# A change to a kernel

A Trainium2 kernel in raw Bass. Each change is traced through the code before it is run; then its result is given, and at the end why.

## The inputs

From the reference program:

~~~python
kernel_name = 'mk_audio_tower_d1_tok_audfeat2048_r4_dbf379'
~~~

The reference program's inputs, by name, type and shape:

~~~text
x: float32 [64, 125, 64]
L0_tok_W: float32 [1024, 512]
L0_tok_b: float32 [512]
L0_tok_g1: float32 [1024]
L0_tok_b1: float32 [1024]
L0_tok_g2: float32 [512]
L0_tok_b2: float32 [512]
L0_attn_W_Q: float32 [16, 128, 512]
L0_attn_W_K: float32 [16, 128, 512]
L0_attn_W_V: float32 [16, 128, 512]
L0_attn_W_O: float32 [16, 512, 128]
L0_ffn_weight: float32 [512, 512]
L0_ffn_weight_scale: float32 []
L0_ffn_bias: float32 [512]
~~~

## The kernel

This version passes the check below. Parts that the changes do not touch are left out, as marked.

~~~python
import math
from contextlib import ExitStack
import concourse.bass as bass
from concourse import mybir
ALU = mybir.AluOpType
ACT = mybir.ActivationFunctionType
AX = mybir.AxisListType
F32 = mybir.dt.float32
F32R = mybir.dt.float32r
BF16 = mybir.dt.bfloat16
I32 = mybir.dt.int32
BATCH, PATCHES = 64, 7
ROWS = BATCH * PATCHES
IN_DIM = 1024
D = 512
WARM_START, WARM_STATS, WARM_RSTD, WARM_SCALE = 14, 2, 3, 3
HEADS, E = 16, 128
TILES = 4
KD_ALL, KD_HALF = D // 128, D // 256
TR = ROWS // TILES
KIN = IN_DIM // 128
PIECES = ((0, 0, KD_HALF), (0, KD_HALF, KD_ALL)) + tuple((t, 0, KD_ALL) for t in range(1, TILES))
RESULTS = tuple((t, slice(0, D)) for t in range(TILES - 1)) + ((TILES - 1, slice(0, D // 2)),
                                                               (TILES - 1, slice(D // 2, D)))
B_LO = 32
TOKW_PIECES = ((0, 2), (2, 4), (4, 6), (6, 8))
KD = D // 128
QKV = 3 * KD * E
WCOLS = QKV + D
SCALE = 1.0 / math.sqrt(E)
LN_EPS, NORM_EPS = 1e-6, 1e-5
ROOTS = {0: LN_EPS, 1: LN_EPS, 2: LN_EPS, 3: LN_EPS, TILES: LN_EPS, 2 * TILES + 1: NORM_EPS, TILES + 2: LN_EPS,
# ... lines 33 to 35 left out
QUANTUM_MIN = 1.5 * 2.0 ** (20 - 6)
NEWTON_SCALE = 2.0 ** 26
NEWTON_STEPS = (3.0, 12.0, 768.0)
RSQRT_SEED = float(0x5F3759DF - 2 ** 31)
def audio_tower(nc, patches, tok_w, heads_w, ffn_w, tok_g1, tok_b1, tok_b, tok_g2, tok_b2,
                ffn_scale, ffn_bias, mask, ident, out):
    with ExitStack() as ctx:
        def sb(name, shape, dt=F32):
            return ctx.enter_context(nc.sbuf_tensor(name, shape, dt))
        def sem(name):
            return ctx.enter_context(nc.semaphore(name))
# ... lines 47 to 60 left out
        h_sb = sb("h_sb", [TR, TILES, D])
        hn_sb = sb("hn_sb", [TR, TILES, D])
        ht_hi = sb("ht_hi", [128, KD, ROWS], F32R)
        ht_lo = sb("ht_lo", [128, KD, ROWS], F32R)
# ... lines 65 to 71 left out
        v_t = sb("v_t", [128, ROWS])
# ... lines 73 to 91 left out
        NCOL = 4 * TILES
        LAST = 3 * TILES
        stats = sb("stats", [TR, NCOL, 2, 6])
        moments = sb("moments", [TR, NCOL, 2])
        vscaled = sb("vscaled", [TR, NCOL])
        newton = sb("newton", [TR, NCOL])
        rstd = sb("rstd", [TR, NCOL])
        nmr = sb("nmr", [TR, NCOL])
        eps_4 = sb("eps_4", [TR, len(ROOTS)])
# ... lines 101 to 109 left out
        bank = [ctx.enter_context(nc.psum_tensor(f"bank{i}", [128, 512], F32)) for i in range(4)]
        acc = [ctx.enter_context(nc.psum_tensor(f"acc{t}", [128, D], F32)) for t in range(TILES)]
# ... lines 112 to 120 left out
        tokw_landed = [sem(f"tokw_landed{i}") for i in range(len(TOKW_PIECES))]
        raw_landed = [sem(f"raw_landed{s}") for s in range(2)]
        ffnw_landed = sem("ffnw_landed")
        out_stored = sem("out_stored")
        dve_step = sem("dve_step")
        eps_ok = sem("eps_ok")
        variance_ok = sem("variance_ok")
        root_ok = sem("root_ok")
        x_scaled = sem("x_scaled")
        x0_half_normed = sem("x0_half_normed")
        x_normed = sem("x_normed")
        xt_ps = sem("xt_ps")
        xt_ok = sem("xt_ok")
        tok_ps = sem("tok_ps")
        h_ok = sem("h_ok")
        hn_scaled = sem("hn_scaled")
        hn_ok = sem("hn_ok")
        ht_ps = sem("ht_ps")
        ht_hi_ok = sem("ht_hi_ok")
        ht_lo_ok = sem("ht_lo_ok")
        qkvw_hi_ok = sem("qkvw_hi_ok")
        qkvw_lo_ok = sem("qkvw_lo_ok")
        outw_hi_ok = sem("outw_hi_ok")
        outw_lo_ok = sem("outw_lo_ok")
        q_ps, k_ps, v_ps = sem("q_ps"), sem("k_ps"), sem("v_ps")
        q_ok, k_ok, vt_ok = sem("q_ok"), sem("k_ok"), sem("vt_ok")
        s_ps = sem("s_ps")
        s_read = sem("s_read")
        shifted = sem("shifted")
        exp_ok = sem("exp_ok")
        prob_ok = sem("prob_ok")
        pt_ps, pt_ok = sem("pt_ps"), sem("pt_ok")
        vn_ps, vn_ok = sem("vn_ps"), sem("vn_ok")
        z_ps, z_hi_ok, z_lo_ok = sem("z_ps"), sem("z_hi_ok"), sem("z_lo_ok")
        o_ps = sem("o_ps")
        turned_ok = sem("turned_ok")
        softmax_step = sem("softmax_step")
# ... lines 158 to 181 left out
        y_ok = sem("y_ok")
        ht_bank = (bank[0], bank[1], bank[3], bank[3])
        block = ctx.enter_context(nc.Block())
        def all_rows(z):
            return z[:].rearrange("p t r -> p (t r)")
        def flat_ffnw(w):
            return w[:].rearrange("p k n -> p (k n)")
        def loop_heads(eng, step):
            with eng.Fori(0, (HEADS - 2) // 2) as i:
                step(i * 2 + 1, i, 1)
                step(i * 2 + 2, i + 1, 0)
        @block.sync
        def _(sp):
            def load(dst, src, landed):
                sp.dma_start(dst, src).then_inc(landed, 16)
            def load_tokw(i):
                a, b = TOKW_PIECES[i]
                load(tokw_raw[:, a:b, :], tok_w[:, a:b, :], tokw_landed[i])
            for c, landed in ((slice(0, 512), x_landed[0]), (slice(512, IN_DIM), x0_rest_landed)):
                load(x_in[:, 0, c], patches[0][:, c], landed)
            load(ident_sb[:], ident, ident_landed)
# ... lines 203 to 222 left out
            def load_head(h, _, s):
                sp.wait_ge(outw_hi_ok, h)
                sp.wait_ge(outw_lo_ok, h)
                sp.dma_start(raw[:, 1 - s, :], heads_w[h + 1]).then_inc(raw_landed[1 - s], 16)
            loop_heads(sp, load_head)
            for i, (t, c) in enumerate(RESULTS):
                sp.wait_ge(y_ok, i + 1)
                sp.dma_start(out[t][:, c], h_sb[:, t, c]).then_inc(out_stored, 16)
            sp.wait_ge(out_stored, 16 * len(RESULTS))
        @block.tensor
        def _(pe):
            def split_product(ps, hi, lo, whi, wlo, first, last):
                nc.tensor.matmul(ps, hi, whi, start=first, stop=False, skip_group_check=True)
                nc.tensor.matmul(ps, hi, wlo, start=False, stop=False, skip_group_check=True)
                return nc.tensor.matmul(ps, lo, whi, start=False, stop=last, skip_group_check=True)
            def keep_warm(n, ps):
                for _ in range(n):
                    nc.tensor.matmul(ps[0:TR, 0:TR], ones_sb[:], ones_sb[:], start=True, stop=True,
                                     skip_group_check=True)
            def patch_transposes(t):
                if t == 0:
                    pe.wait_ge(ident_landed, 16)
                    pe.wait_ge(x0_half_normed, 1)
                else:
                    pe.wait_ge(x_normed, t + 1)
                if t >= 2:
                    pe.wait_ge(xt_ok, KIN * (t - 1))
                for k in range(KIN):
                    if t == 0 and k == KIN // 2:
                        pe.wait_ge(x_normed, 1)
                    b = 2 * (t % 2) + k // 4
                    mm = nc.tensor.transpose(bank[b][:, k % 4 * TR:(k % 4 + 1) * TR],
                                             x_in[:, t, k * 128:(k + 1) * 128], ident_sb[0:TR, 0:TR])
                    if k % 4 == 3:
                        mm.then_inc(xt_ps, 1)
            def embed(t, half, within=None):
                for k in range(half * KIN // 2, (half + 1) * KIN // 2):
                    for i, (first_chunk, _) in enumerate(TOKW_PIECES):
                        if t == 0 and k == first_chunk:
                            pe.wait_ge(tokw_landed[i], 16)
                    pe.wait_ge(xt_ok, KIN * t + k + 1)
                    nc.tensor.matmul(acc[t][0:TR, :], xt[:, t % 2, k * TR:(k + 1) * TR], tokw_raw[:, k, :],
                                     start=(k == 0), stop=False, skip_group_check=True)
                    if k == KIN - 2 and within is not None:
                        within()
                if half == 1:
                    if t == 0:
                        pe.wait_ge(tok_b_lo_ok, 1)
                    nc.tensor.matmul(acc[t][0:TR, :], ones_r[:], tok_b_split[:], start=False, stop=True,
                                     skip_group_check=True).then_inc(tok_ps, 1)
            def stream_transposes(t):
                pe.wait_ge(hn_ok, t + 1)
                if t <= 1:
                    pe.wait_ge(xt_ok, KIN * (TILES - 1))
                if t == 2:
                    pe.wait_ge(xt_ok, KIN * TILES)
                for k in range(KD):
                    last = nc.tensor.transpose(ht_bank[t][:, k * TR:(k + 1) * TR],
                                               hn_sb[:, t, k * 128:(k + 1) * 128], ident_sb[0:TR, 0:TR])
                last.then_inc(ht_ps, 1)
            def residual_transpose(c, t):
                pe.wait_ge(h_ok, max(c, t) + 1)
                nc.tensor.matmul(acc[c][:, t * TR:(t + 1) * TR], h_sb[:, t, c * 128:(c + 1) * 128],
                                 ident_sb[0:TR, 0:TR], start=(t == 0), stop=False, is_transpose=True,
                                 skip_group_check=True)
            def residual_turn(t, c):
                return nc.tensor.matmul(acc[t][0:TR, c * 128:(c + 1) * 128], turned[:, c, t * TR:(t + 1) * TR],
                                        ident_sb[:], start=(c == 0), stop=False, is_transpose=True,
                                        skip_group_check=True)
            pe.wait_ge(ones_ok, 2)
            keep_warm(WARM_START, acc[TILES - 1])
            patch_transposes(0)
            for t in range(TILES):
                embed(t, 0)
                if t == 0:
                    embed(t, 1, within=lambda: patch_transposes(1))
                    continue
                if t + 1 < TILES:
                    patch_transposes(t + 1)
                else:
                    stream_transposes(1)
                embed(t, 1)
# ... lines 305 to 307 left out
            for c in range(TILES - 1):
                for t in range(TILES - 1):
                    residual_transpose(c, t)
            def project(which, ps, s, done=None, rows=slice(0, ROWS), chunks=range(KD)):
                for k in chunks:
                    wh, wl = qkvw_hi[s][:, which, k, :], qkvw_lo[s][:, which, k, :]
                    last = split_product(ps[:, rows], wh, wl, ht_hi[:, k, rows], ht_lo[:, k, rows],
                                         k == 0, k == KD - 1)
                if done is not None:
                    last.then_inc(done, 1)
            def project_q(h, s):
                pe.wait_ge(qkvw_hi_ok, h + 1)
                pe.wait_ge(qkvw_lo_ok, h + 1)
                project(0, bank[0], s, q_ps)
            def project_v(h, s):
                pe.wait_ge(q_ok, h + 1)
                project(2, bank[0], s, v_ps)
            def prob_transposes(h):
                pe.wait_ge(prob_ok, h + 1)
                pe.wait_ge(vn_ok, h + 1)
                for t in range(TILES):
                    last = nc.tensor.transpose(bank[3][0:TR, t * TR:(t + 1) * TR], prob[:, t, :],
                                               ident_sb[0:TR, 0:TR])
                last.then_inc(pt_ps, 1)
            def weigh_values(h, b=2):
                pe.wait_ge(pt_ok, h + 1)
                for t in range(TILES):
                    last = nc.tensor.matmul(bank[b][:, t * TR:(t + 1) * TR], v_nat[:, t, :],
                                            prob_t[:, t, :], start=True, stop=True)
                last.then_inc(z_ps, 1)
            def scores(h):
                pe.wait_ge(k_ok, h + 1)
                for t in range(TILES):
                    c = slice(t * TR, (t + 1) * TR)
                    last = nc.tensor.matmul(bank[1][0:TR, c], q_t[:, c], k_t[:, c], start=True, stop=True)
                last.then_inc(s_ps, 1)
            def value_transposes(h):
                pe.wait_ge(vt_ok, h + 1)
                for t in range(TILES):
                    last = nc.tensor.transpose(bank[3][0:TR, t * E:(t + 1) * E],
                                               v_t[:, t * TR:(t + 1) * TR], ident_sb[:])
                last.then_inc(vn_ps, 1)
            def project_out(h, s):
                pe.wait_ge(outw_hi_ok, h + 1)
# ... lines 352 to 358 left out
                for c in range(KD):
                    last = nc.tensor.matmul(acc[c][:, 0:ROWS], outw_hi[s][:, c * 128:(c + 1) * 128],
                                            all_rows(z_lo), start=False, stop=False, skip_group_check=True)
                last.then_inc(o_ps, 1)
            def head_step(h, _, s):
                project_q(h, s)
                pe.wait_ge(s_read, h)
                project(1, bank[1], s, k_ps)
                prob_transposes(h - 1)
                project_v(h, s)
                weigh_values(h - 1)
                scores(h)
                value_transposes(h)
                project_out(h - 1, 1 - s)
            pe.wait_ge(qkvw_hi_ok, 1)
            pe.wait_ge(qkvw_lo_ok, 1)
            pe.wait_ge(ht_hi_ok, 2)
            pe.wait_ge(ht_lo_ok, 2)
            first_part, last_part = slice(0, 2 * TR), slice(2 * TR, ROWS)
            project(0, bank[0], 0, o_ps, rows=first_part)
            project(1, bank[1], 0, rows=first_part)
            for t in range(TILES - 1):
                residual_transpose(TILES - 1, t)
            project(2, bank[2], 0, rows=first_part, chunks=range(KD // 2))
            stream_transposes(3)
            project(2, bank[2], 0, rows=first_part, chunks=range(KD // 2, KD))
            for c in range(TILES):
                residual_transpose(c, TILES - 1)
            def project_last(which, products, first=False, done=None):
                for k in range(KD):
                    wh, wl = qkvw_hi[0][:, which, k, :], qkvw_lo[0][:, which, k, :]
                    hi, lo = ht_hi[:, k, last_part], ht_lo[:, k, last_part]
                    for w, moving in products(wh, wl, hi, lo):
                        last = nc.tensor.matmul(bank[which][:, last_part], w, moving,
                                                start=first and k == 0 and w is wh, stop=done is not None and k == KD - 1,
                                                skip_group_check=True)
                if done is not None:
                    last.then_inc(done, 1)
            def high(wh, wl, hi, lo):
                return (wh, hi), (wl, hi)
            def low(wh, wl, hi, lo):
                return ((wh, lo),)
            pe.wait_ge(ht_hi_ok, TILES)
            project_last(0, high, first=True)
            project_last(1, high, first=True)
            pe.wait_ge(ht_lo_ok, TILES)
            project_last(0, low, done=q_ps)
            project_last(1, low, done=k_ps)
            project_last(2, high, first=True)
            project_last(2, low, done=v_ps)
            pe.wait_ge(q_ok, 1)
            scores(0)
            value_transposes(0)
            loop_heads(pe, head_step)
            h, s = HEADS - 1, (HEADS - 1) % 2
            project_q(h, s)
            pe.wait_ge(s_read, h)
            project(1, bank[1], s, k_ps)
            prob_transposes(h - 1)
            pe.wait_ge(q_ok, h + 1)
            project(2, bank[0], s, chunks=range(1))
            scores(h)
            project(2, bank[0], s, v_ps, chunks=range(1, KD))
            weigh_values(h - 1)
            value_transposes(h)
# ... lines 424 to 427 left out
            def project_rows(t, i, z_hi, z_lo):
                pe.wait_ge(z_hi_ok, HEADS - 1 + i)
                for z, w in ((z_hi, outw_hi), (z_hi, outw_lo), (z_lo, outw_hi)):
                    if z is z_lo:
                        pe.wait_ge(z_lo_ok, HEADS - 1 + i)
                    last = nc.tensor.matmul(acc[t][0:TR, :], z[:, t, :], w[i][:], start=False,
                                            stop=(i == 1 and z is z_lo), skip_group_check=True)
                if i == 1:
                    last.then_inc(o_ps, 1)
            pe.wait_ge(outw_hi_ok, HEADS)
            pe.wait_ge(outw_lo_ok, HEADS)
# ... lines 439 to 447 left out
            def normed_transposes(t):
                pe.wait_ge(normed_ok, t + 1)
                if t == 0:
                    pe.wait_ge(z_lo_ok, HEADS - 1)
                if t == 2:
                    pe.wait_ge(first_normed_t_ok, 1)
                if t == 3:
                    pe.wait_ge(normed_t_ok, 1)
                for k in range(KD):
                    last = nc.tensor.transpose(bank[2 + t % 2][:, k * TR:(k + 1) * TR],
                                               hn_sb[:, t, k * 128:(k + 1) * 128], ident_sb[0:TR, 0:TR])
                last.then_inc(normed_ps, 1)
            def add_bias(t):
                pe.wait_ge(centred, t + 1)
                nc.tensor.matmul(acc[t][0:TR, :], ones_r[:], ffn_b_split[:], start=False, stop=False,
                                 skip_group_check=True)
            def feed_forward(p):
                t, a, b = PIECES[p]
                pe.wait_ge(xq_ok, p + 1)
                for k in range(a, b):
                    for w in (ffnw_hi, ffnw_lo):
                        last = nc.tensor.matmul(acc[t][0:TR, :], xq_t[:, t, k * TR:(k + 1) * TR], w[:, k, :],
                                                start=False, stop=(k == KD - 1 and w is ffnw_lo),
                                                skip_group_check=True)
                if b == KD:
                    last.then_inc(y_ps, 1)
            pe.wait_ge(ffn_b_lo_ok, 1)
            add_bias(0)
# ... lines 476 to 495 left out
        def _(act):
            def hi_part(dst, src):
                return nc.scalar.copy(dst, src)
            def take_root(c):
                i = list(ROOTS).index(c)
                act.wait_ge(variance_ok, i + 1)
                act.wait_ge(eps_ok, len(ROOTS))
                nc.scalar.activation(root[:, i:i + 1], moments[:, c, 1:2], ACT.Sqrt, bias=eps_4[:, i:i + 1],
                                     scale=4.0).then_inc(root_ok, 1)
            def normalise(t, c=slice(0, IN_DIM)):
                act.wait_ge(x_scaled, t + 1)
                nc.scalar.activation(x_in[:, t, c], x_in[:, t, c], ACT.Identity, bias=nmr[:, t:t + 1],
                                     scale=rstd[:, t:t + 1]).then_inc(x_normed, 1)
            def patch_evacuate(t, between=None):
                for half in range(2):
                    if half == 1 and between is not None:
                        between()
                    act.wait_ge(xt_ps, 2 * t + half + 1)
                    if t >= 2 and half == 0:
                        act.wait_ge(tok_ps, t - 1)
                    for k in range(half * KIN // 2, (half + 1) * KIN // 2):
                        nc.scalar.activation(xt[:, t % 2, k * TR:(k + 1) * TR],
                                             bank[2 * (t % 2) + half][:, k % 4 * TR:(k % 4 + 1) * TR],
                                             ACT.Identity, bias=b1_col[:, k:k + 1],
                                             scale=g1_col[:, k:k + 1]).then_inc(xt_ok, 1)
            def normalise_stream(t):
                c = 2 * TILES + t
                act.wait_ge(hn_scaled, t + 1)
                act.wait_ge(h_ok, t + 1)
                nc.scalar.activation(hn_sb[:, t, :], h_sb[:, t, :], ACT.Identity, bias=nmr[:, c:c + 1],
                                     scale=rstd[:, c:c + 1]).then_inc(hn_ok, 1)
            def stream_evacuate(t):
                act.wait_ge(ht_ps, t + 1)
                hi_part(ht_hi[:, :, t * TR:(t + 1) * TR],
                        ht_bank[t][:, 0:KD * TR].rearrange("p (k r) -> p k r", k=KD)).then_inc(ht_hi_ok, 1)
            def split_qkv(h, r, s):
                act.wait_ge(raw_landed[s], (r + 1) * 16)
                hi_part(qkvw_hi[s][:].rearrange("p a k e -> p (a k e)"),
                        raw[:, s, 0:QKV]).then_inc(qkvw_hi_ok, 1)
            def split_out(h, s):
                hi_part(outw_hi[s][:], raw[:, s, QKV:WCOLS]).then_inc(outw_hi_ok, 1)
            take_root(0)
            normalise(0, slice(IN_DIM // 2, IN_DIM))
            act.wait_ge(cols_landed, 32)
            patch_evacuate(0)
            act.wait_ge(tok_b_landed, 16)
            hi_part(tok_b_split[:], tok_b_raw[:]).then_inc(tok_b_hi_ok, 1)
            take_root(1)
            normalise(1)
            patch_evacuate(1, between=lambda: take_root(2))
            normalise(2)
            take_root(3)
            take_root(TILES)
            normalise(3)
            patch_evacuate(2)
            split_qkv(0, 0, 0)
            split_qkv(1, 0, 1)
            split_out(0, 0)
            normalise_stream(0)
            take_root(2 * TILES + 1)
            patch_evacuate(3)
            stream_evacuate(0)
            take_root(TILES + 2)
            normalise_stream(1)
            stream_evacuate(1)
            take_root(2 * TILES + 2)
            normalise_stream(2)
            stream_evacuate(2)
            take_root(TILES + 3)
            act.wait_ge(late_landed, 64)
            hi_part(ffn_b_split[:], ffn_b_raw[:]).then_inc(ffn_b_hi_ok, 1)
            take_root(2 * TILES + 3)
            stream_evacuate(3)
            nc.scalar.activation(root[:, 0:1], eps_4[:, 0:1], ACT.Exp)
            def exponentiate(h):
                act.wait_ge(shifted, h + 1)
                nc.scalar.activation(prob[:], prob[:], ACT.Exp).then_inc(exp_ok, 1)
            def copy_probs(h):
                act.wait_ge(pt_ps, h + 1)
                nc.scalar.copy(prob_t[:].rearrange("p t r -> p (t r)"),
                               bank[3][0:TR, 0:ROWS]).then_inc(pt_ok, 1)
            def copy_q(h):
                act.wait_ge(q_ps, h + 1)
                nc.scalar.copy(q_t[:], bank[0][:, 0:ROWS]).then_inc(q_ok, 1)
            def copy_k(h):
                act.wait_ge(k_ps, h + 1)
                nc.scalar.copy(k_t[:], bank[1][:, 0:ROWS]).then_inc(k_ok, 1)
            def copy_v(h, b=0):
                act.wait_ge(v_ps, h + 1)
                nc.scalar.copy(v_t[:], bank[b][:, 0:ROWS]).then_inc(vt_ok, 1)
            def copy_v_rows(h):
                act.wait_ge(vn_ps, h + 1)
                nc.scalar.copy(v_nat[:].rearrange("p t e -> p (t e)"), bank[3][0:TR, :]).then_inc(vn_ok, 1)
            def values_hi(h, z_hi=z_hi, b=2):
                act.wait_ge(z_ps, h + 1)
                hi_part(z_hi[:].rearrange("p t r -> p (t r)"), bank[b][:, 0:ROWS]).then_inc(z_hi_ok, 1)
            def head_step(h, r, s):
                exponentiate(h - 1)
                act.wait_ge(o_ps, h)
                split_out(h, s)
                copy_q(h)
                act.wait_ge(v_ps, h)
                split_qkv(h + 1, r if s == 0 else r + 1, 1 - s)
                copy_k(h)
                copy_probs(h - 1)
                copy_v(h)
                values_hi(h - 1)
                copy_v_rows(h)
# ... lines 604 to 612 left out
            for c in range(KD // 2):
                nc.scalar.copy(turned[:, c, :], acc[c][:, 0:ROWS]).then_inc(turned_ok, 1)
            copy_q(h)
            copy_k(h)
            copy_probs(h - 1)
            act.wait_ge(ffnw_scaled, 1)
            hi_part(flat_ffnw(ffnw_hi), flat_ffnw(ffnw_raw)).then_inc(ffnw_hi_ok, 1)
            copy_v(h)
            exponentiate(h)
# ... lines 622 to 626 left out
            def centre(t):
                act.wait_ge(mean_ok, t + 1)
                nc.scalar.activation(centred_sb[:, t, :], acc[t][0:TR, :], ACT.Identity,
                                     bias=moments[:, LAST + t, 0:1], scale=-1.0).then_inc(centred, 1)
            def take_last_roots():
                act.wait_ge(mean_ok, TILES)
                nc.scalar.activation(last_root[:], moments[:, LAST:LAST + TILES, 1], ACT.Sqrt,
                                     bias=eps_4[:, 1:2], scale=4.0).then_inc(last_root_ok, 1)
            def scale_rows(t):
                act.wait_ge(centred, t + 1)
                act.wait_ge(last_rstd_ok, 1)
                nc.scalar.mul(hn_sb[:, t, :], centred_sb[:, t, :],
                              rstd[:, LAST + t:LAST + t + 1]).then_inc(normed_ok, 1)
            def normed_evacuate(t):
                act.wait_ge(normed_ps, t + 1)
                nc.scalar.copy(normed_t[:, t, :], bank[2 + t % 2][:, 0:KD * TR]).then_inc(normed_t_ok, 1)
            def take_quantum(p):
                t, a, b = PIECES[p]
                c = slice(a * TR, b * TR)
                if t == 0:
                    act.wait_ge(first_normed_t_ok, 1)
                else:
                    act.wait_ge(normed_t_ok, t)
                nc.scalar.activation(quantum_t[:, t, c], normed_t[:, t, c], ACT.Abs,
                                     scale=q_factor_20[:]).then_inc(quantum_ok, 1)
            def scale_piece(p):
                t, a, b = PIECES[p]
                c = slice(a * TR, b * TR)
                nc.scalar.mul(rounded_t[:, t, c], normed_t[:, t, c], q_factor[:]).then_inc(scaled_ok, 1)
# ... lines 656 to 677 left out
        def _(dve):
            steps = [0]
            def mark(ins):
                steps[0] += 1
                ins.then_inc(dve_step, 1)
                return steps[0]
            def need(step):
                dve.wait_ge(dve_step, step)
            def link(ins):
                need(mark(ins))
            def lo_part(dst, src, hi):
                return nc.vector.tensor_tensor(dst, src, hi.bitcast(F32), ALU.subtract)
            def moments_of(c, parts, rest_landed=None):
                for i, p in enumerate(parts):
                    if i == 1 and rest_landed is not None:
                        dve.wait_ge(rest_landed, 16)
                    last = nc.vector.bn_stats(stats[:, c, i, :], p)
                link(last)
                aggregate = nc.vector.bn_aggr(moments[:, c, :], stats[:, c, 0:len(parts), :])
                if c not in ROOTS:
                    return mark(aggregate)
                aggregate.then_inc(variance_ok, 1)
            def need_moments(c, step):
                if c in ROOTS:
                    dve.wait_ge(variance_ok, list(ROOTS).index(c) + 1)
                else:
                    need(step)
            def rsqrt_from_roots(columns, between=None):
                minus_v4, done = {}, {}
                for c in columns:
                    need_moments(c, None)
                    minus_v4[c] = mark(nc.vector.tensor_scalar(vscaled[:, c:c + 1], moments[:, c, 1:2], ROOTS[c], -4.0,
                                                               ALU.add, ALU.mult))
                if between is not None:
                    between(0)
                for c in columns:
                    i = list(ROOTS).index(c)
                    dve.wait_ge(root_ok, i + 1)
                    done[c] = mark(nc.vector.reciprocal(rstd[:, c:c + 1], root[:, i:i + 1]))
                if between is not None:
                    between(1)
                for c in columns:
                    v, y, n = vscaled[:, c:c + 1], rstd[:, c:c + 1], newton[:, c:c + 1]
                    need(max(minus_v4[c], done[c]))
                    done[c] = mark(nc.vector.tensor_scalar(n, y, y, v, ALU.mult, ALU.mult))
                for c in columns:
                    y, n = rstd[:, c:c + 1], newton[:, c:c + 1]
                    need(done[c])
                    done[c] = mark(nc.vector.scalar_tensor_tensor(out=y, in0=n, scalar=3.0, in1=y,
                                                                  op0=ALU.add, op1=ALU.mult))
                return max(done.values())
            def rsqrt(columns, moments_step, between=None):
                if all(c in ROOTS for c, _ in columns):
                    return rsqrt_from_roots([c for c, _ in columns], between)
                done = {c: moments_step for c, _ in columns}
                for i in range(2 + 2 * len(NEWTON_STEPS)):
                    for c, eps in columns:
                        v, y, n = vscaled[:, c:c + 1], rstd[:, c:c + 1], newton[:, c:c + 1]
                        need(done[c])
                        if i == 0:
                            ins = nc.vector.tensor_scalar(v, moments[:, c, 1:2], eps, NEWTON_SCALE,
                                                          ALU.add, ALU.mult)
                        elif i == 1:
                            ins = nc.vector.tensor_scalar(y.bitcast(I32), v.bitcast(I32), -0.5, RSQRT_SEED,
                                                          ALU.mult, ALU.add)
                        elif i % 2 == 0:
                            ins = nc.vector.tensor_scalar(n, y, y, v, ALU.mult, ALU.mult)
                        else:
                            ins = nc.vector.scalar_tensor_tensor(out=y, in0=n, scalar=NEWTON_STEPS[i // 2 - 1],
                                                                 in1=y, op0=ALU.subtract, op1=ALU.mult)
                        done[c] = mark(ins)
                    if between is not None:
                        between(i)
                return max(done.values())
            def negative_mean_scaled(c):
                return nc.vector.scalar_tensor_tensor(out=nmr[:, c:c + 1], in0=moments[:, c, 0:1],
                                                      scalar=-1.0, in1=rstd[:, c:c + 1],
                                                      op0=ALU.mult, op1=ALU.mult)
            def patch_moments(t):
                dve.wait_ge(x_landed[t], 16)
                return moments_of(t, [x_in[:, t, i * 512:(i + 1) * 512] for i in range(IN_DIM // 512)],
                                  x0_rest_landed if t == 0 else None)
            def stream_lo(t):
                dve.wait_ge(ht_hi_ok, t + 1)
                c = slice(t * TR, (t + 1) * TR)
                lo_part(ht_lo[:, :, c], ht_bank[t][:, 0:KD * TR].rearrange("p (k r) -> p k r", k=KD),
                        ht_hi[:, :, c]).then_inc(ht_lo_ok, 1)
            stream_step = {}
            def stream_norms(t, own, between=None, patch=None):
                columns, step = [], 0
                if t is not None:
                    c = TILES + t
                    dve.wait_ge(tok_ps, t + 1)
                    step = moments_of(c, [acc[t][0:TR, :]])
                    need_moments(c, step)
                    centred_step = mark(nc.vector.scalar_tensor_tensor(
                        out=hn_sb[:, t, :], in0=acc[t][0:TR, :], scalar=moments[:, c, 0:1], in1=g2_row[:],
                        op0=ALU.subtract, op1=ALU.mult))
                    columns.append((c, LN_EPS))
                if patch is not None:
                    step = max(s for s in (step, patch[1], 0) if s is not None)
                    columns.append((patch[0], LN_EPS))
                if own is not None:
                    step = max(s for s in (step, stream_step[own], 0) if s is not None)
                    columns.append((2 * TILES + own, NORM_EPS))
                need(rsqrt(columns, step, between))
                if patch is not None:
                    negative_mean_scaled(patch[0]).then_inc(x_scaled, 1)
                if own is not None and own < TILES - 1:
                    negative_mean_scaled(2 * TILES + own).then_inc(hn_scaled, 1)
                elif own is not None:
                    p = 2 * TILES + own
                    nc.vector.tensor_scalar(hn_sb[:, own, :], h_sb[:, own, :], moments[:, p, 0:1],
                                            rstd[:, p:p + 1], ALU.subtract, ALU.mult).then_inc(hn_ok, 1)
                if t is not None:
                    need(centred_step)
                    nc.vector.scalar_tensor_tensor(out=h_sb[:, t, :], in0=hn_sb[:, t, :],
                                                   scalar=rstd[:, c:c + 1], in1=b2_row[:],
                                                   op0=ALU.mult, op1=ALU.add).then_inc(h_ok, 1)
                if t is not None:
                    dve.wait_ge(h_ok, t + 1)
                    stream_step[t] = moments_of(2 * TILES + t, [h_sb[:, t, :]])
            def split_qkv(h, s):
                dve.wait_ge(qkvw_hi_ok, h + 1)
                lo_part(qkvw_lo[s][:].rearrange("p a k e -> p (a k e)"), raw[:, s, 0:QKV],
                        qkvw_hi[s][:].rearrange("p a k e -> p (a k e)")).then_inc(qkvw_lo_ok, 1)
            def split_out(h, s):
                dve.wait_ge(outw_hi_ok, h + 1)
                lo_part(outw_lo[s][:], raw[:, s, QKV:WCOLS], outw_hi[s][:]).then_inc(outw_lo_ok, 1)
            nc.vector.memset(ones_sb[:], 1.0).then_inc(ones_ok, 1)
            nc.vector.memset(ffn_b_raw[:], 0.0).then_inc(ffn_b_cleared, 1)
            nc.vector.memset(ones_r[:].bitcast(F32), 1.0).then_inc(ones_ok, 1)
            for i, eps in enumerate(ROOTS.values()):
                nc.vector.memset(eps_4[:, i:i + 1], 4.0 * eps).then_inc(eps_ok, 1)
            need(rsqrt([(0, LN_EPS)], patch_moments(0)))
            negative_mean_scaled(0).then_inc(x_scaled, 1)
            nc.vector.tensor_scalar(x_in[:, 0, 0:IN_DIM // 2], x_in[:, 0, 0:IN_DIM // 2], moments[:, 0, 0:1],
                                    rstd[:, 0:1], ALU.subtract, ALU.mult).then_inc(x0_half_normed, 1)
            need(rsqrt([(1, LN_EPS)], patch_moments(1)))
            negative_mean_scaled(1).then_inc(x_scaled, 1)
            def bias_lo():
                b = slice(B_LO, B_LO + 1)
                dve.wait_ge(tok_b_hi_ok, 1)
                lo_part(tok_b_split[b], tok_b_raw[b], tok_b_split[b]).then_inc(tok_b_lo_ok, 1)
            bias_lo()
            need(rsqrt([(2, LN_EPS)], patch_moments(2)))
            negative_mean_scaled(2).then_inc(x_scaled, 1)
            dve.wait_ge(rows_landed, 32)
            stream_norms(0, None, patch=(3, patch_moments(3)))
            stream_norms(1, 0)
            stream_norms(None, 1, between=lambda i: split_qkv(0, 0) if i == 0 else None)
            stream_norms(2, None, between=lambda i: stream_lo(0) if i == 0 else None)
            stream_norms(None, 2, between=lambda i: stream_lo(1) if i == 0 else None)
            stream_norms(3, None, between=lambda i: stream_lo(2) if i == 0 else None)
            stream_norms(None, 3)
            stream_lo(3)
            flat = prob[:].rearrange("p t r -> p (t r)")
            def over_keys(col):
                return col[:, :, None].to_broadcast([TR, TILES, TR])
            def softmax_shift(h):
                dve.wait_ge(s_ps, h + 1)
                nc.vector.scalar_tensor_tensor(out=flat, in0=bank[1][0:TR, 0:ROWS], scalar=SCALE,
                                               in1=mask_sb[:], op0=ALU.mult, op1=ALU.add).then_inc(s_read, 1)
                dve.wait_ge(s_read, h + 1)
                nc.vector.tensor_reduce(smax[:], prob[:], AX.X, ALU.max).then_inc(softmax_step, 1)
                dve.wait_ge(softmax_step, h * 3 + 1)
                nc.vector.tensor_tensor(prob[:], prob[:], over_keys(smax), ALU.subtract).then_inc(shifted, 1)
            def softmax_scale(h):
                dve.wait_ge(exp_ok, h + 1)
                nc.vector.tensor_reduce(ssum[:], prob[:], AX.X, ALU.add).then_inc(softmax_step, 1)
                dve.wait_ge(softmax_step, h * 3 + 2)
                nc.vector.reciprocal(srec[:], ssum[:]).then_inc(softmax_step, 1)
                dve.wait_ge(softmax_step, h * 3 + 3)
                nc.vector.tensor_tensor(prob[:], prob[:], over_keys(srec), ALU.mult).then_inc(prob_ok, 1)
            def values_lo(h, z_hi=z_hi, z_lo=z_lo, b=2):
                dve.wait_ge(z_hi_ok, h + 1)
                lo_part(z_lo[:].rearrange("p t r -> p (t r)"), bank[b][:, 0:ROWS],
                        z_hi[:].rearrange("p t r -> p (t r)")).then_inc(z_lo_ok, 1)
            def head_step(h, r, s):
                softmax_shift(h - 1)
                softmax_scale(h - 1)
                split_out(h, s)
                split_qkv(h + 1, 1 - s)
                values_lo(h - 1)
            b = slice(B_LO, B_LO + 1)
            dve.wait_ge(ffn_b_hi_ok, 1)
            lo_part(ffn_b_split[b], ffn_b_raw[b], ffn_b_split[b]).then_inc(ffn_b_lo_ok, 1)
            split_out(0, 0)
            split_qkv(1, 1)
# ... lines 867 to 876 left out
            nc.vector.tensor_scalar(flat_ffnw(ffnw_raw), flat_ffnw(ffnw_raw), ffn_scale_col[:], None,
                                    ALU.mult).then_inc(ffnw_scaled, 1)
            dve.wait_ge(pt_ps, h)
            softmax_shift(h)
            softmax_scale(h)
            values_lo(h - 1)
            dve.wait_ge(ffnw_hi_ok, 1)
            lo_part(flat_ffnw(ffnw_lo), flat_ffnw(ffnw_raw), flat_ffnw(ffnw_hi)).then_inc(ffnw_lo_ok, 1)
            values_lo(h, z_last_hi, z_last_lo, 0)
            def magnitude(t):
                dve.wait_ge(centred, t + 1)
                return nc.vector.tensor_reduce(tile_max[:, t:t + 1], centred_sb[:, t, :], AX.X, ALU.max,
                                               apply_absolute_value=True)
            def last_moments(t):
                dve.wait_ge(o_ps, HEADS + t)
                link(nc.vector.bn_stats(stats[:, LAST + t, 0, :], acc[t][0:TR, :]))
                nc.vector.bn_aggr(moments[:, LAST + t, :], stats[:, LAST + t, 0:1, :]).then_inc(mean_ok, 1)
            def last_rstds():
                c = slice(LAST, LAST + TILES)
                v, rs, n = vscaled[:, c], rstd[:, c], newton[:, c]
                dve.wait_ge(mean_ok, TILES)
                minus_v4 = mark(nc.vector.tensor_scalar(v, moments[:, c, 1], NORM_EPS, -4.0, ALU.add, ALU.mult))
                dve.wait_ge(last_root_ok, 1)
                link(nc.vector.reciprocal(rs, last_root[:]))
                link(nc.vector.tensor_tensor(n, rs, rs, ALU.mult))
                need(minus_v4)
                link(nc.vector.tensor_tensor(n, n, v, ALU.mult))
                nc.vector.scalar_tensor_tensor(out=rs, in0=n, scalar=3.0, in1=rs,
                                               op0=ALU.add, op1=ALU.mult).then_inc(last_rstd_ok, 1)
            last_moments(0)
            last_moments(1)
# ... lines 908 to 925 left out
            nc.vector.tensor_scalar(q_factor[:], q_factor_20[:], -1.0 / SHIFT_20, None,
                                    ALU.mult).then_inc(factor_ok, 1)
            def round_piece(p):
                t, a, b = PIECES[p]
# ... lines 930 to 949 left out
            for t, c in RESULTS:
                dve.wait_ge(y_ps, t + 1)
                nc.vector.tensor_copy(h_sb[:, t, c], acc[t][0:TR, c]).then_inc(y_ok, 1)
def kernel(**inputs):
    import numpy as _np
# ... lines 955 to 960 left out
    def chunked(w):
        return w.reshape(w.shape[0] // 128, 128, w.shape[1]).transpose(1, 0, 2)
    def head_in(w):
        return w.reshape(HEADS, E, KD, 128).transpose(0, 3, 2, 1).reshape(HEADS, 128, KD * E)
# ... lines 965 to 967 left out
    own = (r[:, None] // PATCHES) == (r[None, :] // PATCHES)
# ... lines 969 to 972 left out
    arrays = {
# ... lines 974 to 984 left out
        "mask": c(_np.tile(mask, (1, TILES))),
# ... lines 986 to 988 left out
    args = [nc.dram_tensor(n, v.shape, _mybir.dt.from_np(v.dtype), kind="ExternalInput").ap()
            for n, v in arrays.items()]
    out = nc.dram_tensor("out", (TILES, TR, D), _mybir.dt.float32, kind="ExternalOutput").ap()
# ... lines 992 to 995 left out
~~~

## The check

Each version is built for the chip and then run in the instruction-level simulator with its race detector on. The run must end, and the outputs must be finite and agree with the reference within bounds. A version can fail by a data race, a semaphore race, a deadlock, NaN or inf, wrong values, a read of memory that it has not written, or a refusal by the build. The simulator fills memory that was never written with NaN and refuses most reads of bytes that still belong to an earlier tile. The race detector takes semaphore waits and drains, with what follows from them, as order. Queue order serves between TensorE's matmuls and transposes, except in the row-tile case below; on another engine it does not order a compute instruction's write after an earlier compute instruction's read, whatever the distance. It also counts as data races, when nothing orders them, two engines on one PSUM bank and 32-partition quadrant, reads included; two matmuls from different row tiles of one tiling mode into one bank and quadrant; and two Pool instructions in which different Q7 cores both read or both write the same 16 partitions, the cores being counted from each operand's start partition. A wait on an engine's compute instruction covers its earlier compute instructions. Most reads of SBUF or PSUM bytes last written under another tensor's name are refused, padding included.

## Change 1, to the kernel above

~~~diff
--- before.py
+++ after.py
@@ -136,6 +136,8 @@
         hn_scaled = sem("hn_scaled")
         hn_ok = sem("hn_ok")
         ht_ps = sem("ht_ps")
+        hn_first_ok = sem("hn_first_ok")
+        ht_kept = sem("ht_kept")
         ht_hi_ok = sem("ht_hi_ok")
         ht_lo_ok = sem("ht_lo_ok")
         qkvw_hi_ok = sem("qkvw_hi_ok")
@@ -271,12 +273,18 @@
                     nc.tensor.matmul(acc[t][0:TR, :], ones_r[:], tok_b_split[:], start=False, stop=True,
                                      skip_group_check=True).then_inc(tok_ps, 1)
             def stream_transposes(t):
-                pe.wait_ge(hn_ok, t + 1)
+                if t == TILES - 1:
+                    pe.wait_ge(ht_kept, 1)
+                    pe.wait_ge(hn_first_ok, 1)
+                else:
+                    pe.wait_ge(hn_ok, t + 1)
                 if t <= 1:
                     pe.wait_ge(xt_ok, KIN * (TILES - 1))
                 if t == 2:
                     pe.wait_ge(xt_ok, KIN * TILES)
                 for k in range(KD):
+                    if t == TILES - 1 and k == KD // 2:
+                        pe.wait_ge(hn_ok, t + 1)
                     last = nc.tensor.transpose(ht_bank[t][:, k * TR:(k + 1) * TR],
                                                hn_sb[:, t, k * 128:(k + 1) * 128], ident_sb[0:TR, 0:TR])
                 last.then_inc(ht_ps, 1)
@@ -524,6 +532,8 @@
                 act.wait_ge(h_ok, t + 1)
                 nc.scalar.activation(hn_sb[:, t, :], h_sb[:, t, :], ACT.Identity, bias=nmr[:, c:c + 1],
                                      scale=rstd[:, c:c + 1]).then_inc(hn_ok, 1)
+            def keep_stream(t):
+                nc.scalar.copy(v_t[:], ht_bank[t][:, 0:KD * TR]).then_inc(ht_kept, 1)
             def stream_evacuate(t):
                 act.wait_ge(ht_ps, t + 1)
                 hi_part(ht_hi[:, :, t * TR:(t + 1) * TR],
@@ -562,6 +572,7 @@
             normalise_stream(2)
             stream_evacuate(2)
             take_root(TILES + 3)
+            keep_stream(2)
             act.wait_ge(late_landed, 64)
             hi_part(ffn_b_split[:], ffn_b_raw[:]).then_inc(ffn_b_hi_ok, 1)
             take_root(2 * TILES + 3)
@@ -760,7 +771,11 @@
             def stream_lo(t):
                 dve.wait_ge(ht_hi_ok, t + 1)
                 c = slice(t * TR, (t + 1) * TR)
-                lo_part(ht_lo[:, :, c], ht_bank[t][:, 0:KD * TR].rearrange("p (k r) -> p k r", k=KD),
+                turned_rows = ht_bank[t][:, 0:KD * TR]
+                if t == TILES - 2:
+                    dve.wait_ge(ht_kept, 1)
+                    turned_rows = v_t[:]
+                lo_part(ht_lo[:, :, c], turned_rows.rearrange("p (k r) -> p k r", k=KD),
                         ht_hi[:, :, c]).then_inc(ht_lo_ok, 1)
             stream_step = {}
             def stream_norms(t, own, between=None, patch=None):
@@ -787,8 +802,10 @@
                     negative_mean_scaled(2 * TILES + own).then_inc(hn_scaled, 1)
                 elif own is not None:
                     p = 2 * TILES + own
-                    nc.vector.tensor_scalar(hn_sb[:, own, :], h_sb[:, own, :], moments[:, p, 0:1],
-                                            rstd[:, p:p + 1], ALU.subtract, ALU.mult).then_inc(hn_ok, 1)
+                    for half, done in enumerate((hn_first_ok, hn_ok)):
+                        d = slice(half * D // 2, (half + 1) * D // 2)
+                        nc.vector.tensor_scalar(hn_sb[:, own, d], h_sb[:, own, d], moments[:, p, 0:1],
+                                                rstd[:, p:p + 1], ALU.subtract, ALU.mult).then_inc(done, 1)
                 if t is not None:
                     need(centred_step)
                     nc.vector.scalar_tensor_tensor(out=h_sb[:, t, :], in0=hn_sb[:, t, :],
@@ -828,8 +845,9 @@
             stream_norms(None, 1, between=lambda i: split_qkv(0, 0) if i == 0 else None)
             stream_norms(2, None, between=lambda i: stream_lo(0) if i == 0 else None)
             stream_norms(None, 2, between=lambda i: stream_lo(1) if i == 0 else None)
-            stream_norms(3, None, between=lambda i: stream_lo(2) if i == 0 else None)
+            stream_norms(3, None)
             stream_norms(None, 3)
+            stream_lo(2)
             stream_lo(3)
             flat = prob[:].rearrange("p t r -> p (t r)")
             def over_keys(col):
~~~

### Trace

1. The diff, hunk by hunk.
 - Semaphores `hn_first_ok` and `ht_kept` are added.
 - `stream_transposes(3)` swaps its entry wait `hn_ok >= 4` for `ht_kept >= 1` and `hn_first_ok >= 1`, then takes `hn_ok >= 4` before k = 2. Bank 3, `hn_sb[:, 3]`.
 - `keep_stream(t)` is new on ACT: bank 3 columns 0:448 are copied to `v_t`, incrementing `ht_kept`.
 - ACT calls `keep_stream(2)` after `take_root(TILES + 3)`.
 - `stream_lo(2)` waits for `ht_kept` and reads `v_t` instead of bank 3.
 - The DVE normalisation of tile 3 becomes two halves of 256 columns, signalling `hn_first_ok` and then `hn_ok`.
 - `stream_lo(2)` moves from inside `stream_norms(3, None)` to after `stream_norms(None, 3)`.

2. Shapes and legality. TR = 448 / 4 = 112, so KD * TR = 448 = ROWS. `v_t` is `[128, ROWS]` in F32, and the copy is [128, 448] to [128, 448]. The transposes of tile 2 turn 112 rows by 128 columns into 128 partitions by 112 columns, four times, so all 448 columns on 128 partitions are written. ScalarE may read PSUM and write SBUF. `v_t[:]` rearranged with k = 4 gives [128, 4, 112], which matches `ht_hi[:, :, c]`. In DVE's subtract both SBUF inputs now start at partition 0, the same quadrant, so the cross-quadrant hazard in the Trainium skill's VectorE page does not arise.

3. Does `keep_stream(2)` read bank 3 while it holds tile 2? `ht_bank` is `(bank[0], bank[1], bank[3], bank[3])`. ACT has already run `act.wait_ge(ht_ps, t + 1)` with t = 2 in `stream_evacuate(2)`, so the tile 2 transposes are complete. The next PE write to bank 3 is `stream_transposes(3)`, and before k = 0 it executes `pe.wait_ge(ht_kept, 1)`. The single increment sits on the copy itself, and that wait also covers ACT's earlier read in `stream_evacuate(2)`. The old protection was DVE's `stream_lo(2)` preceding `hn_ok` number 4. DVE no longer reads bank 3 for tile 2, so nothing of that protection is still needed.

4. Could another engine be in bank 3 during the copy? After tile 2's transposes PE writes banks 0, 1, 2 and `acc` in the printed lines. DVE at that time is in `stream_norms(3, None)` or later, reading `acc[3]`. Lines 305 to 307 are left out; they lie before PE's projections and are unchanged. The printed users of bank 3 do not overlap the copy.

5. Tile 3 in bank 3. PE writes k = 0..3 and increments `ht_ps` to 4 on the last. ACT evacuates after `ht_ps >= 4`; DVE's `stream_lo(3)` reads after `ht_hi_ok >= 4`, hence after ACT's read. The next PE write is `value_transposes(0)`, behind `pe.wait_ge(ht_lo_ok, TILES)`. The fourth increment of `ht_lo_ok` is still `stream_lo(3)`, because the calls remain in order 0, 1, 2, 3.

6. Halves against transposes. `half * D // 2` gives 0:256 and 256:512. Transposes k = 0, 1 read columns 0:256 and need `hn_first_ok`; k = 2, 3 read 256:512 behind `hn_ok >= 4`, placed at k == 2. While PE reads the first half, DVE writes only the second. Both halves overwrite the centred values that DVE's own `h_sb` instruction read; that read is ordered by `dve.wait_ge(h_ok, t + 1)` with t = 3, before the moments. `rstd` column 11 is covered by `need(rsqrt(...))`, and moments 11 by `variance_ok` in `need_moments`. Arithmetic per element is unchanged.

7. Can `hn_ok` be met by the wrong increment? ACT gives three increments (tiles 0, 1, 2) and DVE gives the fourth. PE's wait for 3 in tile 2 must not be met by DVE's. Formerly DVE waited for `ht_hi_ok >= 3` in `stream_lo(2)` before its increment, and that wait has moved behind it. What replaces it? `rsqrt_from_roots` for column 11 waits for its entry of `root_ok`. ACT calls `take_root` in the order 0, 1, 2, 3, 4, 9, 6, 10, 7, 11, and DVE produces those variances in the same order, so column 11 is number ten. `take_root(11)` follows `normalise_stream(2)` and `stream_evacuate(2)` on ACT, and the latter waited for `ht_ps >= 3`, which PE signals after passing its `hn_ok >= 3`. Part of `ROOTS` is left out, but the sequence is fixed by the printed calls. No semaphore race comes from the move.

8. Other accesses that leaned on the moved DVE wait: in `stream_norms(3, None)` and `stream_norms(None, 3)` DVE writes `h_sb[:, 3]`, `hn_sb[:, 3]` and columns 7 and 11 of the small statistics buffers. Tile 2's ACT reads use columns 10 and `h_sb[:, 2]`, which are different bytes. `ht_lo` for tile 2 is written later, and its consumer `project_last` still waits for `ht_lo_ok >= 4`. Earlier projections read only rows of tiles 0 and 1, with `ht_lo_ok >= 2` satisfied by `stream_lo(0)` and `stream_lo(1)`.

9. Lifetime of `v_t`. Write: `keep_stream(2)`. Read: `stream_lo(2)`, after its own `dve.wait_ge(ht_kept, 1)`. Next write: `copy_v` for head 0, behind `act.wait_ge(v_ps, h + 1)`. `v_ps` first rises at `project_last(2, low, done=v_ps)`, after PE waited for `ht_lo_ok >= 4`, which includes DVE's read. Thus the overwrite is ordered through DVE, PE and ACT, and the write-after-write by ACT follows along the same chain. `value_transposes(0)` reads only after `vt_ok`. The head 0 ACT lines 604 to 612 are partly out of view; every `copy_v` needs `v_ps >= 1`.

10. Is there a cycle? ACT reaches `keep_stream(2)` after `take_root(7)`, needing DVE's variance of column 7, which needs `tok_ps >= 4` from `embed(3, 1)`, well before PE's `ht_kept` wait. DVE's `stream_norms(3, None)` now needs less than before. ACT then passes `late_landed` and `take_root(11)`, whose variance DVE gives at the end of `stream_norms(3, None)`. DVE writes both halves, so PE can finish tile 3 once its projections and `residual_transpose` waits (`h_ok >= 4`) are through. `stream_lo(2)` needs `ht_hi_ok >= 3` and `ht_kept`, both already given. `stream_lo(3)` needs `ht_hi_ok >= 4` from ACT's `stream_evacuate(3)`, which needs only `ht_ps >= 4`. The chain ends.

11. Values. `v_t` holds the same fp32 numbers that bank 3 held, since a ScalarE copy of fp32 to an F32 tensor is not rounded to F32R. The subtraction with `hi.bitcast(F32)` gives the same low part. Two added semaphores are small next to the 256 on the core, of which some are reserved, though the full count is partly left out.

12. Weighing. The riskiest new access is the early overwrite of bank 3 by tile 3, closed by `pe.wait_ge(ht_kept, 1)`; next is the borrowed `v_t`, closed by `ht_lo_ok >= 4` before `v_ps`. The moved wait for `hn_ok` is replaced by the column 11 root. No fault was found, so the forecast is a pass, with the remaining doubt on unseen lines.

Verdict before the run: it passes the check (chance of passing: 92 in 100).

### Result

The version passed the check. It also gave the right result on a Trainium2 chip.

## Why change 1 passed

A near version failed with a data race:

~~~text
PsumBankConflict: PSUM bank conflict (core 0): Activation READ(bank3) and the earlier PE WRITE(bank3) both use PSUM bank 3, partitions 0-31, and nothing orders them: the earlier instruction is PE instruction #143 and engine Activation is only synchronized with PE instructions through #141.
Prior Instruction I-330 :  PE Matmult out=[dt.float32@bank3_set+336:[[512, 128], [1, 112]]] in=[dt.float32@ident_sb_set:[[128, 112], [1, 112]], dt.float32@hn_sb_set+1920:[[2048, 112], [1, 128]]] start_tensor_calc=True stop_tensor_calc=True is_transpose=True tile_size=(128, 128) tile_position=(0, 0)  update:S[ht_ps]++1
[cut]
~~~

From that version to this one (the hunks that bear on the fault; 3 others are left out):

~~~diff
--- before.py
+++ after.py
@@ -287,5 +285,4 @@
                 for k in range(KD):
                     if t == TILES - 1 and k == KD // 2:
-                        last.then_inc(ht_first_ps, 1)
                         pe.wait_ge(hn_ok, t + 1)
                     last = nc.tensor.transpose(ht_bank[t][:, k * TR:(k + 1) * TR],
@@ -541,11 +535,4 @@
             def keep_stream(t):
                 nc.scalar.copy(v_t[:], ht_bank[t][:, 0:KD * TR]).then_inc(ht_kept, 1)
-            def stream_evacuate_last(t):
-                for half, (turned_half, done) in enumerate(((ht_first_ps, ht_first_hi_ok), (ht_ps, ht_hi_ok))):
-                    act.wait_ge(turned_half, 1 if half == 0 else t + 1)
-                    k = slice(half * KD_HALF, (half + 1) * KD_HALF)
-                    hi_part(ht_hi[:, k, t * TR:(t + 1) * TR],
-                            ht_bank[t][:, half * KD_HALF * TR:(half + 1) * KD_HALF * TR]
-                            .rearrange("p (k r) -> p k r", k=KD_HALF)).then_inc(done, 1)
             def stream_evacuate(t):
                 act.wait_ge(ht_ps, t + 1)
@@ -590,5 +577,5 @@
             hi_part(ffn_b_split[:], ffn_b_raw[:]).then_inc(ffn_b_hi_ok, 1)
             take_root(2 * TILES + 3)
-            stream_evacuate_last(3)
+            stream_evacuate(3)
             nc.scalar.activation(root[:, 0:1], eps_4[:, 0:1], ACT.Exp)
             def exponentiate(h):
~~~

Tile 3's transposes now start while only the first half of `hn_sb` is ready. The place most open to a break is bank 3, where ACT could read while PE still writes. The rule comes from the PSUM page of the Trainium skill and from the message: two engines must be ordered per bank and 32-partition quadrant, even at disjoint columns.

This version increments `ht_ps` only on the k = 3 transpose, and `stream_evacuate(3)` executes `act.wait_ge(ht_ps, t + 1)`, that is 4, before its read. DVE's read follows through `ht_hi_ok`.

The near version put `last.then_inc(ht_first_ps, 1)` on the k = 1 transpose, and `stream_evacuate_last` read the first two blocks of bank 3 after `ht_first_ps` reached 1. The transposes k = 2 and 3 into the same bank were then unordered with that read. The message fits: the PE write is at `bank3_set+336` (3 × 112, so k = 3) with `update:S[ht_ps]++1`, instruction #143, while Activation is synchronized only through #141, which by count is k = 1.

The other new risk, tile 3 overwriting tile 2's data, is held by `pe.wait_ge(ht_kept, 1)`; removing that wait was not run.

The trace in hindsight. The forecast was right. Step 5 decided it: tile 3 increments `ht_ps` to 4 on the last transpose and ACT evacuates only after that. Step 3 closed the overwrite of tile 2, and step 9 the borrowed `v_t`. Step 12 ranked the overwrite of bank 3 as the riskiest access; the near version's message concerns the evacuation of tile 3, which step 5 had closed in one line. Steps 4 and 9 touched left-out lines (305 to 307, and 604 to 612), and step 7 touched the partly hidden `ROOTS`. The pass finds no fault from them in the simulator, and the separate chip run gave the right result.

To carry over. When work on one PSUM bank is split into halves so that a reader can start earlier, check that the reader on another engine waits for the producer's last write to that bank and quadrant, or that the producer's remaining writes there wait for the reader. A wait for only the half that it reads is not enough by itself.
